# A change to a kernel

A Trainium2 kernel in Tile. Each change is traced through the code before it is run; then its result is given, and at the end why.

## The inputs

The reference program's inputs, by name, type and shape:

~~~text
L0_attn_x: float32 [1, 1024, 512]
L0_attn_Wq: float32 [4096, 512]
L0_attn_Wk: float32 [1024, 512]
L0_attn_Wv: float32 [1024, 512]
L0_attn_Wo: float32 [512, 4096]
L0_attn_q_norm_w: float32 [128]
L0_attn_k_norm_w: float32 [128]
L0_ffn_gate_w: int32 [512, 1792]
L0_ffn_gate_z: int32 [4, 1792]
L0_ffn_gate_s: float32 [4, 1792]
L0_ffn_up_w: int32 [512, 1792]
L0_ffn_up_z: int32 [4, 1792]
L0_ffn_up_s: float32 [4, 1792]
L0_ffn_down_w: int32 [1792, 512]
L0_ffn_down_z: int32 [14, 512]
L0_ffn_down_s: float32 [14, 512]
~~~

## The kernel

This version passes the check below. Lines that stand in the diff are not repeated here, as marked.

~~~python
import math
from contextlib import ExitStack
import numpy as np
import concourse.bass as bass
import concourse.tile as tile
from concourse import mybir
from concourse.masks import make_identity
from concourse._compat import with_exitstack
F32 = mybir.dt.float32
F32R = mybir.dt.float32r
F16 = mybir.dt.float16
BF16 = mybir.dt.bfloat16
I32 = mybir.dt.int32
AF = mybir.ActivationFunctionType
ALU = mybir.AluOpType
AX = mybir.AxisListType
PSUM = bass.MemoryType.PSUM
DRAM = bass.MemoryType.DRAM
P = 128
S = 1024
DM = 512
H = 32
HKV = 8
NH = 4
HD = 128
FF = 1792
NI = FF // P
NT = S // P
KT = DM // P
QB = 256
NQT = QB // P
MAGIC = 0x5F3759DF
Q_SCALE = 2.0**11
P_SCALE = 2.0**14
V_SCALE = 2.0**14
AV_LAG = 8
# ... lines 37 to 42 stand in the diff
def attention_gated_by_ffn_kernel(ctx, tc, x, gu_w, gu_z, gu_s, dn_w, dn_z, dn_s, wq, wkv, wo, qnw, knw, out):
    nc = tc.nc
    ve, se, ge, te, sp = nc.vector, nc.scalar, nc.gpsimd, nc.tensor, nc.sync
    const = ctx.enter_context(tc.tile_pool(name="const", bufs=1))
    dram = ctx.enter_context(tc.tile_pool(name="scratch", bufs=1, space=DRAM))
    psum = ctx.enter_context(tc.tile_pool(name="psum", bufs=2, space=PSUM))
    def ps2(name):
        return psum.tile([P, 2, 512], F32, tag="s", name=name)
    def ps1(tag, name):
        return psum.tile([P, 512], F32, tag=tag, name=name)
    def rsqrt_seed(v, y):
        ve.tensor_scalar(y.bitcast(I32), v.bitcast(I32), 1, None, ALU.logical_shift_right)
        ve.tensor_scalar(y.bitcast(I32), y.bitcast(I32), -1, MAGIC, ALU.mult, ALU.add)
    def rsqrt_steps(pool, v, y, name):
        t = pool.tile([P, v.shape[1]], F32, name=f"{name}_t")
        rsqrt_seed(v, y)
        yield
        for _ in range(3):
            ve.scalar_tensor_tensor(t, v, -0.5, y, ALU.mult, ALU.mult)
            ve.tensor_tensor(t, t, y, ALU.mult)
            yield
            ve.scalar_tensor_tensor(y, t, 1.5, y, ALU.add, ALU.mult)
            yield
    def split_r(src, hi, lo):
        se.copy(hi, src)
        ve.tensor_tensor(lo, src, hi.bitcast(F32), ALU.subtract)
    def mm3(ps, lhs, rhs, first, last):
        (lh, ll), (rh, rl) = lhs, rhs
        te.matmul(ps, lhsT=lh, rhs=rh, start=first, stop=False)
        te.matmul(ps, lhsT=lh, rhs=rl, start=False, stop=False)
        te.matmul(ps, lhsT=ll, rhs=rh, start=False, stop=last)
    ident = const.tile([P, P], F32, name="ident")
    make_identity(nc, ident)
    ones_bf = const.tile([P, P], BF16, name="ones_bf")
    ve.memset(ones_bf, 1.0)
    ones11 = const.tile([1, 1], F32, name="ones11")
    ve.memset(ones11, 1.0)
    rv = const.tile([P, HKV], F32, name="rv")
    wn = const.tile([P, HD], F32, name="wn")
    cs = const.tile([P, 1], F32, name="cs")
    rc = const.tile([P, 1], F32, name="rc")
    kd = [dram.tile([NT, P, 2 * HD], F16, name=f"kd{g}") for g in range(HKV)]
# ... lines 85 to 94 stand in the diff
    xtl = xp.tile([P, KT, S], F32R, name="xtl")
    wp = left.enter_context(tc.tile_pool(name="w", bufs=1))
    ffn = ExitStack()
    fp = ffn.enter_context(tc.tile_pool(name="ffn", bufs=1, side="right"))
    h = fp.tile([P, NI, S], F32, name="h")
    gp = ffn.enter_context(tc.tile_pool(name="gu", bufs=2, side="right"))
    gu_raw, gu_hl = {}, {}
    def gu_load(it):
        wi = gp.tile([P, KT, 256], I32, tag="wi", name=f"gui{it}")
# ... lines 104 to 125 stand in the diff
        cols = slice(tb * 512, tb * 512 + 512)
        for m in range(2):
            ws = slice(m * P, m * P + P)
            for j in range(KT):
                mm3(ps[:, m, :], (wh[:, j, ws], wl[:, j, ws]), (xth[:, j, cols], xtl[:, j, cols]), j == 0, j == KT - 1)
        return ps
    def gu_act(it, tb, ps):
        sg = gp.tile([P, 512], F32, tag="sg", name=f"sg{it}_{tb}")
        se.activation(sg, ps[:, 0, :], AF.Silu)
        ve.tensor_tensor(h[:, it, tb * 512 : tb * 512 + 512], sg, ps[:, 1, :], ALU.mult)
    mv = [const.tile([P, 2, 2], F32, name=f"mv{i}") for i in range(NT // 2)]
    rstd, xs, xn, xt_ps = {}, {}, {}, {}
    def ln_load(t):
        if t < NT // 2:
            xs[t] = gp.tile([P, DM], F32, tag="dsi" if t % 2 else "dzi", name=f"xs{t}")
        else:
            k = t - NT // 2
            xs[t] = h[:, NI - 2 + k // 2, (k % 2) * DM : (k % 2 + 1) * DM]
        sp.dma_start(xs[t], x[t * P : (t + 1) * P, :])
    def ln_stats(t):
        st = const.tile([P, 6], F32, tag="st", name=f"st{t}", bufs=2)
        ve.bn_stats(st, xs[t])
        ve.bn_aggr(mv[t // 2][:, t % 2, :], st)
    def ln_rstd(i):
        var = const.tile([P, 2], F32, tag="var", name=f"var{i}", bufs=2)
        ve.tensor_scalar(var, mv[i][:, :, 1], 1e-5, None, ALU.add)
        y = const.tile([P, 2], F32, name=f"rstd{i}")
        rstd[i] = y
        yield
        yield from rsqrt_steps(const, var, y, f"ln{i}")
    def ln_norm(t):
        xn[t] = gp.tile([P, DM], F32, tag="hl" if t % 2 else "hh", name=f"xn{t}")
        i = t // 2
        ve.tensor_scalar(xn[t], xs[t], mv[i][:, t % 2, 0:1], rstd[i][:, t % 2 : t % 2 + 1], ALU.subtract, ALU.mult)
    def ln_transpose(t):
        xt_ps[t] = ps1("o" if t % 2 else "m", f"xt_ps{t}").rearrange("p (j c) -> p j c", j=KT)
        src = xn[t].rearrange("p (c j) -> p j c", j=KT)
        for j in range(KT):
            te.transpose(xt_ps[t][:, j, :], src[:, j, :], ident)
# ... lines 165 to 171 stand in the diff
            if k in (1, 4):
                ln_stats(2 * a + 2 + (k == 4))
# ... lines 174 to 179 stand in the diff
        ln_load(t)
    gu_load(0)
# ... lines 182 to 195 stand in the diff
    gu_split(1)
    for t in range(4, NT):
        ln_split(t)
    gu_act(0, 0, ps)
    gu_act(1, 0, gu_products(1, 0))
    gu_load(2)
    gu_dequant(2)
# ... lines 203 to 216 stand in the diff
        tb, it = dn_steps[k]
        if it % 2 == 0:
            wi = gp.tile([P, 2, DM], I32, tag="wi", name=f"dni{k}")
            sp.dma_start(wi, dn_w[it * P : (it + 2) * P, :].rearrange("(t p) c -> p t c", p=P))
            wf = gp.tile([P, 2, DM], F32, tag="wf", name=f"dnf{k}")
            wh = gp.tile([P, 2, DM], F32R, tag="wh", name=f"dnh{k}")
            wl = gp.tile([P, 2, DM], F32R, tag="wl", name=f"dnl{k}")
            dn_raw["pair"] = (wi, wf, wh, wl)
        zi = gp.tile([P, DM], I32, tag="dzi", name=f"dnz{k}")
        si = gp.tile([P, DM], F32, tag="dsi", name=f"dns{k}")
        sp.dma_start(zi, dn_z[it].partition_broadcast(P))
        sp.dma_start(si, dn_s[it].partition_broadcast(P))
        dn_raw[k] = tuple(w[:, it % 2, :] for w in dn_raw["pair"]) + (zi, si)
    def dn_dequant(k):
        wi, wf, wh, wl, zi, si = dn_raw[k]
        ve.tensor_tensor(wf, wi, zi, ALU.subtract)
        ge.tensor_tensor(wf, wf, si, ALU.mult)
    def dn_split(k):
        tb, it = dn_steps[k]
        wi, wf, wh, wl, zi, si = dn_raw.pop(k)
        hh = gp.tile([P, 512], F32R, tag="hh", name=f"hh{k}")
        hl = gp.tile([P, 512], F32R, tag="hl", name=f"hl{k}")
# ... lines 239 to 306 stand in the diff
            if self.kind == "kv":
# ... lines 308 to 330 stand in the diff
                mm3(ps, (xth[:, j, rows], xtl[:, j, rows]), (self.wh[:, j, :], self.wl[:, j, :]), j == 0, j == KT - 1)
            se.copy(self.f[half][:, r], ps[:, : n * HD].rearrange("p (g d) -> p g d", g=n))
# ... lines 333 to 339 stand in the diff
                for i in range(2):
                    sp.dma_start(vd[2 * self.i + i][:, t, :], v16[:, i].rearrange("p a d -> p (a d)"))
        def inverse(self, half):
            m = HT * self.n
            a = fq.tile([P, m], F32, tag="ms", name=f"ms_{self.name}_{half}")
            y = fq.tile([P, m], F32, tag="inv", name=f"inv_{self.name}_{half}")
            w = fq.tile([P, m], F32, tag="nwt", name=f"nwt_{self.name}_{half}")
            ve.tensor_scalar(a, self.ss[half].rearrange("p t g -> p (t g)"), 1.0 / HD, 1e-6, ALU.mult, ALU.add)
            rsqrt_seed(a, y)
            for step in range(3):
                c = Q_SCALE if step == 2 and self.kind == "q" else 1.0
                ge.tensor_tensor(w, a, y, ALU.mult)
                ge.tensor_tensor(w, w, y, ALU.mult)
                ge.tensor_scalar(w, w, -0.5 * c, 1.5 * c, ALU.mult, ALU.add)
                ge.tensor_tensor(y, y, w, ALU.mult)
            self.inv[half] = y
        def normalize(self, t):
            half, r, n = t // HT, t % HT, self.n
            f = self.f[half][:, r]
            ib = self.inv[half][:, n * r : n * r + n].unsqueeze(2).to_broadcast([P, n, HD])
            ge.tensor_tensor(f, f, ib, ALU.mult)
        def halves(self, t):
            f = self.f[t // HT][:, t % HT]
            n = self.n
            if self.kind == "q":
                a16 = fq.tile([P, 2, n, HD], F16, tag="a16", name=f"q16_{self.i}_{t}", bufs=3)
                hi, lo = a16[:, 0], a16[:, 1]
            else:
                a16 = fq.tile([P, 2, 2, HD], F16, tag="a16", name=f"k16_{self.i}_{t}", bufs=3)
                hi, lo = a16[:, :, 0, :], a16[:, :, 1, :]
                ve.tensor_tensor(f, f, wn.unsqueeze(1).to_broadcast([P, 2, HD]), ALU.mult)
            ve.tensor_copy(hi, f)
            ve.tensor_tensor(lo, f, hi, ALU.subtract)
            tr = fq.tile([P, 2 * n, P], F16, tag="tr", name=f"tr_{self.name}_{t}", bufs=3)
            sp.dma_start_transpose(tr, a16.rearrange("p a g d -> p (a g d)"))
            if self.kind == "q":
                sp.dma_start(qd[self.i][t], tr.rearrange("p c t -> p (c t)"))
# ... lines 377 to 398 stand in the diff
            finishing.pop(0)()
    def queue_half(p, half):
        ts = range(half * HT, half * HT + HT)
        def first(t):
            p.inverse(half)
            p.normalize(t)
        def middle(t):
            p.normalize(t)
            p.halves(t - 1)
        finishing.append(lambda: first(ts[0]))
# ... lines 409 to 429 stand in the diff
    def load_group(g):
        kT[g] = ap1.tile([P, NT, 2, P], F16, tag="kT", name=f"kT{g}")
        sp.dma_start(kT[g].rearrange("p t a k -> p t (a k)"), kd[g].rearrange("t p c -> p t c"))
        vT[g] = ap1.tile([P, NT, 2, HD], F16, tag="vT", name=f"vT{g}")
        sp.dma_start(vT[g].rearrange("p t a d -> p t (a d)"), vd[g])
    def load_queries(g, qb):
        qT[g, qb] = ap1.tile([P, NQT, 2, NH, P], F16, tag="qT", name=f"qT{g}_{qb}")
        sp.dma_start(
# ... lines 438 to 448 stand in the diff
    def relative(u):
        g, qb, hh = units[u]
        w = QB * (qb + 1)
        trel[u] = ap1.tile([P, S], F32, tag="trel", name=f"trel{u}")
        ge.tensor_scalar(trel[u][:, S - w :], nrel[:, S - w :], rc, float(SLOPES[g * NH + hh]), ALU.mult, ALU.mult)
    s_ps, pf, rows16, p16, av_ps, op_ps, later = {}, {}, {}, {}, {}, {}, []
    def scores(u, qt):
        g, qb, hh = units[u]
        w = (NQT * qb + qt + 1) * P
        ps = ps2(f"s{u}_{qt}").rearrange("p a c -> p (a c)")
        q = qT[g, qb][:, qt]
        for c0 in range(0, w, 512):
            c1 = min(w, c0 + 512)
            kt = kT[g][:, c0 // P : c1 // P]
            mm3(ps[:, c0:c1], (q[:, 0, hh, :], q[:, 1, hh, :]), (kt[:, :, 0, :], kt[:, :, 1, :]), True, True)
        s_ps[u, qt] = ps[:, :w]
    def exponentials(u, qt):
        ps = s_ps.pop((u, qt))
        w = ps.shape[1]
# ... lines 468 to 474 stand in the diff
        pf[u, qt] = p.rearrange("p (t k) -> p t k", k=P)
    def split_hi(u, qt):
        least, total, inverse, scale = rows16[u]
        if qt == 0:
# ... lines 479 to 491 stand in the diff
        )
    def values(u, part):
        g, qb, hh = units[u]
        nk = NQT * (qb + 1)
        if part == 0:
            av_ps[u] = ps1("o", f"av{u}")[:, :QB]
        ps = av_ps[u]
        per = nk // NQT
        for kt in range(part * per, part * per + per):
            c0 = max(0, kt - NQT * qb) * P
            mm3(
                ps[:, c0:],
                (vT[g][:, kt, 0, :], vT[g][:, kt, 1, :]),
                (pT[u][:, kt, 0, c0:], pT[u][:, kt, 1, c0:]),
                kt == 0,
# ... lines 507 to 514 stand in the diff
    def heads_lo(u):
# ... lines 516 to 563 stand in the diff
        if done is not None:
            heads_hi(done)
        for stage, lag in ((exponentials, 1), (split_hi, NQT + 1), (split_lo, NQT + 2)):
            if at(n - lag):
                stage(*at(n - lag))
# ... lines 569 to 589 stand in the diff
    a = {n: np.asarray(v) for n, v in inputs.items()}
    gu = np.stack([a["L0_ffn_gate_w"].reshape(P, KT, NI, P), a["L0_ffn_up_w"].reshape(P, KT, NI, P)], axis=3)
    wq = a["L0_attn_Wq"].T.reshape(P, KT, HKV, NH * HD)
    wk = a["L0_attn_Wk"].T.reshape(P, KT, HKV // 2, 2 * HD)
    wv = a["L0_attn_Wv"].T.reshape(P, KT, HKV // 2, 2 * HD)
    def pairs(n):
        return np.stack([a[f"L0_ffn_gate_{n}"].reshape(KT, NI, P), a[f"L0_ffn_up_{n}"].reshape(KT, NI, P)], axis=2).reshape(KT, NI, 2 * P)
    laid = {
        "x": a["L0_attn_x"].reshape(S, DM),
        "gu_w": gu.transpose(2, 0, 1, 3, 4).reshape(NI, P, KT, 2 * P),
        "gu_z": pairs("z"),
        "gu_s": pairs("s"),
        "dn_w": a["L0_ffn_down_w"],
        "dn_z": a["L0_ffn_down_z"],
        "dn_s": a["L0_ffn_down_s"],
        "wq": wq.transpose(2, 0, 1, 3),
        "wkv": np.concatenate([wk, wv], axis=3).transpose(2, 0, 1, 3),
        "wo": a["L0_attn_Wo"].T,
        "qnw": a["L0_attn_q_norm_w"],
        "knw": a["L0_attn_k_norm_w"],
    }
    nc = bacc.Bacc("TRN2", target_bir_lowering=False, num_devices=1)
    arrays, args = {}, []
    for name, v in laid.items():
        v = np.ascontiguousarray(v)
        arrays[f"in_{name}"] = v
        args.append(nc.dram_tensor(f"in_{name}", v.shape, mybir.dt.from_np(v.dtype), kind="ExternalInput").ap())
    args.append(nc.dram_tensor("out_y", (S, DM), F32, kind="ExternalOutput").ap())
    ET = mybir.EngineType
    with tile.TileContext(nc) as tc, tc.manual_schedule(engines={ET.PE, ET.DVE, ET.Activation, ET.Pool}):
        attention_gated_by_ffn_kernel(tc, *args)
    r = run_bass_kernel_spmd(nc, [arrays], core_ids=[0])
    return np.asarray(r.results[0]["out_y"]).reshape(1, S, DM)
~~~

## The check

Each version is built for the chip and then run in the instruction-level simulator with its race detector on. The run must end, and the outputs must be finite and agree with the reference within bounds. A version can fail by a data race, a semaphore race, a deadlock, NaN or inf, wrong values, a read of memory that it has not written, or a refusal by the build. The simulator fills memory that was never written with NaN and refuses most reads of bytes that still belong to an earlier tile. Tile gives a tile its slot at its first write; tiles of one tag take their slots in the order in which the code first writes them, while other ready work may be reordered; a deadlock over slots is found when the kernel is built.

## Change 1, to the kernel above

~~~diff
--- before.py
+++ after.py
@@ -37,6 +37,7 @@
 PF_BUFS = 5
 P16_BUFS = 4
 PT_BUFS = 4
+EARLY = 4
 _START = 2 ** (-(2 ** (-(math.log2(H) - 3))))
 SLOPES = np.array([_START * _START**i for i in range(H)], dtype=np.float32)
 @with_exitstack
@@ -85,10 +86,6 @@
     vd = [dram.tile([P, NT, 2 * HD], F16, name=f"vd{g}") for g in range(HKV)]
     qd = [dram.tile([NT, P, 2 * NH * HD], F16, name=f"qd{g}") for g in range(HKV)]
     gd = dram.tile([NT, P, DM], F32, name="gd")
-    ap1 = ctx.enter_context(tc.tile_pool(name="attn1", bufs=2))
-    nrel = ap1.tile([P, S], F32, name="nrel", bufs=1)
-    ge.iota(nrel, pattern=[[-1, S]], base=S - P, channel_multiplier=1, allow_small_or_imprecise_dtypes=True)
-    ge.affine_select(nrel, nrel, pattern=[[-1, S]], compare_op=ALU.is_ge, fill=1e20, base=S - P, channel_multiplier=1)
     left = ExitStack()
     xp = left.enter_context(tc.tile_pool(name="xnT", bufs=1))
     xth = xp.tile([P, KT, S], F32R, name="xth")
@@ -104,22 +101,27 @@
         sp.dma_start(wi, gu_w[it])
         zi = gp.tile([P, 256], I32, tag="zi", name=f"guz{it}")
         si = gp.tile([P, 256], F32, tag="si", name=f"gus{it}")
-        for gr in range(KT):
-            rows = slice(gr * 32, gr * 32 + 32)
-            sp.dma_start(zi[rows, :], gu_z[gr, it].partition_broadcast(32))
-            sp.dma_start(si[rows, :], gu_s[gr, it].partition_broadcast(32))
+        sp.dma_start(zi, gu_z[:, it].unsqueeze(1).to_broadcast([KT, P // KT, 256]))
+        sp.dma_start(si, gu_s[:, it].unsqueeze(1).to_broadcast([KT, P // KT, 256]))
         gu_raw[it] = (wi, zi, si)
-    def gu_dequant(it):
-        wi, zi, si = gu_raw.pop(it)
-        wf = gp.tile([P, KT, 256], F32, tag="wf", name=f"guf{it}")
-        ve.tensor_tensor(wf, wi, zi.unsqueeze(1).to_broadcast([P, KT, 256]), ALU.subtract)
-        ge.tensor_tensor(wf, wf, si.unsqueeze(1).to_broadcast([P, KT, 256]), ALU.mult)
-        gu_raw[it] = wf
-    def gu_split(it):
-        wh = gp.tile([P, KT, 256], F32R, tag="wh", name=f"guh{it}")
-        wl = gp.tile([P, KT, 256], F32R, tag="wl", name=f"gul{it}")
-        split_r(gu_raw.pop(it), wh, wl)
-        gu_hl[it] = (wh, wl)
+    def gu_dequant(it, half=None):
+        wi, zi, si = gu_raw[it][:3]
+        if len(gu_raw[it]) == 3:
+            wf = gp.tile([P, KT, 256], F32, tag="wf", name=f"guf{it}")
+            gu_raw[it] += (wf,)
+        wf = gu_raw[it][3]
+        c = slice(0, 256) if half is None else slice(half * P, half * P + P)
+        shape = list(wf[:, :, c].shape)
+        ve.tensor_tensor(wf[:, :, c], wi[:, :, c], zi[:, c].unsqueeze(1).to_broadcast(shape), ALU.subtract)
+        ge.tensor_tensor(wf[:, :, c], wf[:, :, c], si[:, c].unsqueeze(1).to_broadcast(shape), ALU.mult)
+    def gu_split(it, half=None):
+        if it not in gu_hl:
+            wh = gp.tile([P, KT, 256], F32R, tag="wh", name=f"guh{it}")
+            wl = gp.tile([P, KT, 256], F32R, tag="wl", name=f"gul{it}")
+            gu_hl[it] = (wh, wl)
+        c = slice(0, 256) if half is None else slice(half * P, half * P + P)
+        wh, wl = gu_hl[it]
+        split_r(gu_raw[it][3][:, :, c], wh[:, :, c], wl[:, :, c])
     def gu_products(it, tb):
         wh, wl = gu_hl[it]
         ps = ps2(f"gu_ps{it}_{tb}")
@@ -165,7 +167,7 @@
     def ln_split(t):
         cols = slice(t * P, (t + 1) * P)
         split_r(xt_ps[t], xth[:, :, cols], xtl[:, :, cols])
-    def ln_pairs(a):
+    def ln_pairs(a, extra=None):
         for t in (2 * a, 2 * a + 1):
             ln_stats(t)
         for k, _ in enumerate(ln_rstd(a)):
@@ -174,6 +176,8 @@
         for k, _ in enumerate(ln_rstd(a + 1)):
             if k in (1, 4):
                 ln_norm(2 * a + (k == 4))
+            if k == 6 and extra:
+                extra()
         for t in (2 * a + 2, 2 * a + 3):
             ln_norm(t)
     for t in range(4):
@@ -182,14 +186,15 @@
     for t in range(4, NT):
         ln_load(t)
     gu_load(1)
-    ln_pairs(0)
-    gu_dequant(0)
+    ln_pairs(0, lambda: gu_dequant(0, 0))
+    gu_dequant(0, 1)
     for t in range(4):
         ln_transpose(t)
         ln_split(t)
-    gu_split(0)
+    gu_split(0, 0)
+    gu_split(0, 1)
+    gu_dequant(1)
     ln_pairs(2)
-    gu_dequant(1)
     ps = gu_products(0, 0)
     for t in range(4, NT):
         ln_transpose(t)
@@ -203,14 +208,6 @@
     gu_act(0, 1, gu_products(0, 1))
     gu_split(2)
     gu_act(1, 1, gu_products(1, 1))
-    for it in range(2, NI):
-        if it + 1 < NI:
-            gu_load(it + 1)
-            gu_dequant(it + 1)
-        gu_act(it, 0, gu_products(it, 0))
-        if it + 1 < NI:
-            gu_split(it + 1)
-        gu_act(it, 1, gu_products(it, 1))
     dn_raw, dn_hl = {}, {}
     dn_steps = [(tb, it) for tb in range(2) for it in range(NI)]
     def dn_load(k):
@@ -239,68 +236,52 @@
         split_r(h[:, it, tb * 512 : tb * 512 + 512], hh, hl)
         split_r(wf, wh, wl)
         dn_hl[k] = (hh, hl, wh, wl)
-    projections = []
-    for k in range(2):
-        dn_load(k)
-        dn_dequant(k)
-    dn_split(0)
-    nd = len(dn_steps)
-    for k, (tb, it) in enumerate(dn_steps):
-        if it == 0:
-            if tb:
-                pair = [ps2(f"dn_ps{tb}_{i}") for i in range(2)]
-                acc = [pair[i // 2][:, i % 2, :] for i in range(4)]
-            else:
-                acc = [ps1("o" if i % 2 else "m", f"dn_ps{tb}_{i}") for i in range(4)]
-        if k + 2 < nd:
-            dn_load(k + 2)
-            dn_dequant(k + 2)
-        if k + 1 < nd:
-            dn_split(k + 1)
-        hh, hl, wh, wl = dn_hl.pop(k)
-        for i in range(4):
-            c = slice(i * P, i * P + P)
-            mm3(acc[i], (hh[:, c], hl[:, c]), (wh, wl), it == 0, it == NI - 1)
-        if it == NI - 1:
-            for i in range(4):
-                go = gp.tile([P, DM], F32, tag="sg", name=f"go{tb}_{i}")
-                se.activation(go, acc[i], AF.Silu)
-                sp.dma_start(gd[tb * 4 + i], go)
-    ffn.close()
-    fq = ctx.enter_context(tc.tile_pool(name="finish", bufs=2, side="right"))
-    qp = left.enter_context(tc.tile_pool(name="qkv", bufs=1))
+    for it in range(2, NI):
+        if it + 1 < NI:
+            gu_load(it + 1)
+            gu_dequant(it + 1)
+        else:
+            for k in range(2):
+                dn_load(k)
+                dn_dequant(k)
+        gu_act(it, 0, gu_products(it, 0))
+        if it + 1 < NI:
+            gu_split(it + 1)
+        else:
+            dn_split(0)
+        gu_act(it, 1, gu_products(it, 1))
     HT = NT // 2
-    qwb = qp.tile([P, HD], F32, name="qwb")
-    kwb = qp.tile([P, HD], F32, name="kwb")
-    sp.dma_start(qwb, qnw.partition_broadcast(P))
-    sp.dma_start(kwb, knw.partition_broadcast(P))
-    wm = qp.tile([P, 1], F32, name="wm")
-    ve.tensor_tensor(wn, qwb, kwb, ALU.mult)
-    ve.tensor_reduce(wm, wn, AX.X, ALU.max, apply_absolute_value=True)
-    ve.tensor_scalar(wm, wm, 1e-5, None, ALU.max)
-    ve.tensor_scalar(cs, wm, 1.0 / (Q_SCALE * Q_SCALE * math.sqrt(HD)), None, ALU.mult)
-    ve.reciprocal(rc, cs)
-    ve.reciprocal(wm, wm)
-    ve.tensor_scalar(wn, wn, wm, -Q_SCALE, ALU.mult, ALU.mult)
+    qwb = wp.tile([P, HD], F32, name="qwb")
+    kwb = wp.tile([P, HD], F32, name="kwb")
+    wm = wp.tile([P, 1], F32, name="wm")
+    def norm_weights():
+        sp.dma_start(qwb, qnw.partition_broadcast(P))
+        sp.dma_start(kwb, knw.partition_broadcast(P))
+        ve.tensor_tensor(wn, qwb, kwb, ALU.mult)
+        ve.tensor_reduce(wm, wn, AX.X, ALU.max, apply_absolute_value=True)
+        ve.tensor_scalar(wm, wm, 1e-5, None, ALU.max)
+        ve.tensor_scalar(cs, wm, 1.0 / (Q_SCALE * Q_SCALE * math.sqrt(HD)), None, ALU.mult)
+        ve.reciprocal(rc, cs)
+        ve.reciprocal(wm, wm)
+        ve.tensor_scalar(wn, wn, wm, -Q_SCALE, ALU.mult, ALU.mult)
     class Projection:
         def __init__(self, k, kind, i):
             self.k, self.kind, self.i, self.name = k, kind, i, f"{kind}{i}"
             self.n = NH if kind == "q" else 2
-            self.pool = qp if k % 2 else wp
             self.f, self.ss, self.inv = {}, {}, {}
         def load(self):
-            self.raw = self.pool.tile([P, KT, 512], F32, tag="raw", name=f"w{self.name}")
+            self.raw = wp.tile([P, KT, 512], F32, tag="raw", name=f"w{self.name}", bufs=2)
             sp.dma_start(self.raw, (wq if self.kind == "q" else wkv)[self.i])
         def squares(self):
             if self.kind == "kv":
-                self.sq = qp.tile([P, KT, 256], BF16, tag="sq", name=f"sq{self.i}")
+                self.sq = wp.tile([P, KT, 256], BF16, tag="sq", name=f"sq{self.i}")
                 se.activation(self.sq, self.raw[:, :, 256:512], AF.Square)
         def norms(self):
             if self.kind == "kv":
                 pn = ps2(f"n2_ps{self.i}")[:, 0, :256]
                 for j in range(KT):
                     te.matmul(pn, lhsT=ones_bf, rhs=self.sq[:, j, :], start=j == 0, stop=j == KT - 1)
-                self.al = qp.tile([P, 256], F32, tag="al", name=f"al{self.i}")
+                self.al = wp.tile([P, 256], F32, tag="al", name=f"al{self.i}")
                 ve.tensor_scalar(self.al, pn, DM / V_SCALE**2, 1e-30, ALU.mult, ALU.max)
                 rsqrt_seed(self.al, self.al)
         def scale(self):
@@ -308,23 +289,23 @@
                 pr = ps2(f"al_ps{self.i}")[:, 0, 0:2]
                 for i in range(2):
                     te.matmul(pr[:, i : i + 1], lhsT=self.al[0:1, i * HD : (i + 1) * HD], rhs=ones11, start=True, stop=True)
-                ri = qp.tile([P, 2], F32, tag="ri", name=f"ri{self.i}")
+                ri = wp.tile([P, 2], F32, tag="ri", name=f"ri{self.i}")
                 ve.reciprocal(ri, pr)
                 ve.tensor_scalar(rv[:, 2 * self.i : 2 * self.i + 2], ri, 1.0 / P_SCALE, None, ALU.mult)
                 wv = self.raw[:, :, 256:512]
                 ve.tensor_tensor(wv, wv, self.al.unsqueeze(1).to_broadcast([P, KT, 256]), ALU.mult)
         def split(self, j):
             if j == 0:
-                self.wh = self.pool.tile([P, KT, 512], F32R, tag="wh", name=f"wh_{self.name}")
-                self.wl = self.pool.tile([P, KT, 512], F32R, tag="wl", name=f"wl_{self.name}")
+                self.wh = wp.tile([P, KT, 512], F32R, tag="wh", name=f"wh_{self.name}", bufs=2)
+                self.wl = wp.tile([P, KT, 512], F32R, tag="wl", name=f"wl_{self.name}", bufs=2)
             se.copy(self.wh[:, j], self.raw[:, j])
-            ge.tensor_tensor(self.wl[:, j], self.raw[:, j], self.wh[:, j].bitcast(F32), ALU.subtract)
+            ve.tensor_tensor(self.wl[:, j], self.raw[:, j], self.wh[:, j].bitcast(F32), ALU.subtract)
         def tile(self, t):
             n, half, r = self.n, t // HT, t % HT
             if r == 0:
                 self.f[half] = fq.tile([P, HT, n, HD], F32, tag="f", name=f"f_{self.name}_{half}", bufs=3)
                 self.ss[half] = fq.tile([P, HT, n], F32, tag="ss", name=f"ss_{self.name}_{half}", bufs=3)
-                self.jk = qp.tile([P, NH, HD], BF16, tag="jk", name=f"jk_{self.name}_{half}")
+                self.jk = wp.tile([P, NH, HD], BF16, tag="jk", name=f"jk_{self.name}_{half}")
             ps = ps1("o" if t % 2 else "m", f"ps_{self.name}_{t}")
             rows = slice(t * P, (t + 1) * P)
             for j in range(KT):
@@ -333,7 +314,7 @@
             for i in range(n):
                 se.activation(self.jk[:, i], ps[:, i * HD : (i + 1) * HD], AF.Square, accum_out=self.ss[half][:, r, i : i + 1])
             if self.kind == "kv":
-                v16 = qp.tile([P, 2, 2, HD], F16, tag="v16", name=f"v16_{self.i}_{t}", bufs=3)
+                v16 = wp.tile([P, 2, 2, HD], F16, tag="v16", name=f"v16_{self.i}_{t}", bufs=3)
                 vp = ps[:, 256:512].rearrange("p (g d) -> p g d", g=2)
                 se.copy(v16[:, :, 0, :], vp)
                 ve.tensor_tensor(v16[:, :, 1, :], vp, v16[:, :, 0, :], ALU.subtract)
@@ -377,22 +358,55 @@
             else:
                 for i in range(2):
                     sp.dma_start(kd[2 * self.i + i][t], tr[:, 2 * i : 2 * i + 2].rearrange("p c t -> p (c t)"))
+    projections = []
     for pr in range(HKV // 2):
         for kind, i in (("kv", pr), ("q", 2 * pr), ("q", 2 * pr + 1)):
             projections.append(Projection(len(projections), kind, i))
-    def prepare(p, t):
-        if t == 0:
-            p.load()
-        elif t == 1:
-            p.squares()
-        elif t == 2:
-            p.norms()
-        elif t == 3:
-            p.scale()
-        else:
-            p.split(t - 4)
-    for t in range(NT):
-        prepare(projections[0], t)
+    def prepare(k, t):
+        if k < len(projections):
+            p = projections[k]
+            if t == 0:
+                p.squares()
+            elif t == 1:
+                p.norms()
+            elif t == 2:
+                p.scale()
+            elif t < 7:
+                p.split(t - 3)
+    nd = len(dn_steps)
+    for k, (tb, it) in enumerate(dn_steps):
+        if it == 0:
+            if tb:
+                pair = [ps2(f"dn_ps{tb}_{i}") for i in range(2)]
+                acc = [pair[i // 2][:, i % 2, :] for i in range(4)]
+            else:
+                acc = [ps1("o" if i % 2 else "m", f"dn_ps{tb}_{i}") for i in range(4)]
+        if k + 2 < nd:
+            dn_load(k + 2)
+            dn_dequant(k + 2)
+        if k + 1 < nd:
+            dn_split(k + 1)
+        hh, hl, wh, wl = dn_hl.pop(k)
+        for i in range(4):
+            c = slice(i * P, i * P + P)
+            mm3(acc[i], (hh[:, c], hl[:, c]), (wh, wl), it == 0, it == NI - 1)
+        if k == 4:
+            projections[0].load()
+            projections[1].load()
+            norm_weights()
+        if k >= nd - 8:
+            prepare(0, k - nd + 8)
+        if it == NI - 1:
+            for i in range(4):
+                go = gp.tile([P, DM], F32, tag="sg", name=f"go{tb}_{i}")
+                se.activation(go, acc[i], AF.Silu)
+                sp.dma_start(gd[tb * 4 + i], go)
+    ffn.close()
+    fq = ctx.enter_context(tc.tile_pool(name="finish", bufs=2, side="right"))
+    ap1 = ctx.enter_context(tc.tile_pool(name="attn1", bufs=2, side="right"))
+    nrel = ap1.tile([P, S], F32, name="nrel", bufs=1)
+    ge.iota(nrel, pattern=[[-1, S]], base=S - P, channel_multiplier=1, allow_small_or_imprecise_dtypes=True)
+    ge.affine_select(nrel, nrel, pattern=[[-1, S]], compare_op=ALU.is_ge, fill=1e20, base=S - P, channel_multiplier=1)
     finishing = []
     def finish_step():
         if finishing:
@@ -409,21 +423,8 @@
         for t in ts[1:]:
             finishing.append(lambda t=t: middle(t))
         finishing.append(lambda: p.halves(ts[-1]))
-    for k, p in enumerate(projections):
-        for t in range(NT):
-            if k + 1 < len(projections):
-                prepare(projections[k + 1], t)
-            p.tile(t)
-            finish_step()
-            if len(finishing) > HT:
-                finish_step()
-            if t % HT == HT - 1:
-                queue_half(p, t // HT)
-    left.close()
-    ap2 = ctx.enter_context(tc.tile_pool(name="attn2", bufs=2))
-    y = ap2.tile([P, NT, DM], F32, name="y", bufs=1)
     NB = S // QB
-    units = [(g, qb, hh) for g in range(HKV) for qb in range(NB) for hh in range(NH)]
+    units = [(g, qb, hh) for g in range(HKV) for qb in reversed(range(NB)) for hh in range(NH)]
     kT, vT, qT, woh, wol = {}, {}, {}, {}, {}
     trel, pT, oT, wor = {}, {}, {}, {}
     state = {}
@@ -438,11 +439,11 @@
             qT[g, qb].rearrange("p t a g q -> p t (a g q)"), qd[g][qb * NQT : (qb + 1) * NQT].rearrange("t p c -> p t c")
         )
     def load_wo(g, i):
-        wor[g, i] = ap2.tile([P, DM], F32, tag="wor", name=f"wor{g}_{i}", bufs=2)
+        wor[g, i] = late[0].tile([P, DM], F32, tag="wor", name=f"wor{g}_{i}", bufs=2)
         sp.dma_start(wor[g, i], wo[(g * NH + i) * HD : (g * NH + i + 1) * HD, :])
     def split_wo(g, i):
-        woh[g, i] = ap2.tile([P, DM], F32R, tag="woh", name=f"woh{g}_{i}", bufs=5)
-        wol[g, i] = ap2.tile([P, DM], F32R, tag="wol", name=f"wol{g}_{i}", bufs=5)
+        woh[g, i] = late[0].tile([P, DM], F32R, tag="woh", name=f"woh{g}_{i}", bufs=5)
+        wol[g, i] = late[0].tile([P, DM], F32R, tag="wol", name=f"wol{g}_{i}", bufs=5)
         raw = wor.pop((g, i))
         se.copy(woh[g, i], raw)
         ge.tensor_tensor(wol[g, i], raw, woh[g, i].bitcast(F32), ALU.subtract)
@@ -468,7 +469,7 @@
         if qt == 0:
             rows16[u] = [ap1.tile([P, NQT], F32, tag=f"row{k}", name=f"row{k}_{u}", bufs=4) for k in range(4)]
         least, total, inverse, scale = rows16[u]
-        p = ap2.tile([P, S], F32, tag="pf", name=f"pf{u}_{qt}", bufs=PF_BUFS)[:, :w]
+        p = ap1.tile([P, S], F32, tag="pf", name=f"pf{u}_{qt}", bufs=PF_BUFS)[:, :w]
         c = slice(qt, qt + 1)
         ve.tensor_tensor_reduce(p, ps, trel[u][:, S - w :], cs, 3e38, ALU.add, ALU.min, least[:, c])
         se.activation(p, p, AF.Exp, bias=least[:, c], scale=-1.0, accum_out=total[:, c])
@@ -479,13 +480,13 @@
             ve.reciprocal(inverse, total)
             ve.tensor_scalar(scale, inverse, P_SCALE, None, ALU.mult)
         nk = pf[u, qt].shape[1]
-        p16[u, qt] = ap2.tile([P, NT, 2, P], F16, tag="p16", name=f"p16_{u}_{qt}", bufs=P16_BUFS)[:, :nk]
+        p16[u, qt] = ap1.tile([P, NT, 2, P], F16, tag="p16", name=f"p16_{u}_{qt}", bufs=P16_BUFS)[:, :nk]
         se.activation(p16[u, qt][:, :, 0, :], pf[u, qt], AF.Copy, scale=scale[:, qt : qt + 1])
     def split_lo(u, qt):
         p, h16 = pf.pop((u, qt)), p16.pop((u, qt))
         nk = p.shape[1]
         if qt == 0:
-            pT[u] = ap2.tile([P, NT, 2, QB], F16, tag="pT", name=f"pT{u}", bufs=PT_BUFS)
+            pT[u] = late[0].tile([P, NT, 2, QB], F16, tag="pT", name=f"pT{u}", bufs=PT_BUFS)
         ve.scalar_tensor_tensor(h16[:, :, 1, :], p, rows16[u][3][:, qt : qt + 1], h16[:, :, 0, :], ALU.mult, ALU.subtract)
         sp.dma_start_transpose(
             pT[u][:, :nk, :, qt * P : qt * P + P].rearrange("p t a q -> p (t a) q"), h16.rearrange("p t a k -> p (t a k)")
@@ -507,8 +508,8 @@
                 kt == nk - 1,
             )
     def heads_hi(u):
-        oh = ap2.tile([P, QB], F32R, tag="oh", name=f"oh{u}", bufs=9)
-        ol = ap2.tile([P, QB], F32R, tag="ol", name=f"ol{u}", bufs=9)
+        oh = late[0].tile([P, QB], F32R, tag="oh", name=f"oh{u}", bufs=9)
+        ol = late[0].tile([P, QB], F32R, tag="ol", name=f"ol{u}", bufs=9)
         g = units[u][0]
         se.activation(oh, av_ps[u], AF.Copy, scale=rv[:, g : g + 1])
         oT[u] = (oh, ol)
@@ -516,48 +517,59 @@
         oh, ol = oT[u]
         g = units[u][0]
         ve.scalar_tensor_tensor(ol, av_ps.pop(u), rv[:, g : g + 1], oh.bitcast(F32), ALU.mult, ALU.subtract)
+    def block(b):
+        return units[b * NH][:2]
+    nb = len(units) // NH
     def out_proj(b, i, part):
-        g, qb = divmod(b, NB)
         if part == 0:
-            op_ps[b, i] = ps1("m", f"op{b}_{i}")
+            op_ps[b, i] = last_ps[:, i, :] if b == nb - 1 else ps1("m", f"op{b}_{i}")
         oh, ol = oT[b * NH + part]
+        g = block(b)[0]
         cols = slice(i * P, i * P + P)
         mm3(op_ps[b, i], (oh[:, cols], ol[:, cols]), (woh[g, part], wol[g, part]), part == 0, part == NH - 1)
+    gates = {}
+    def gate_and_residual(b):
+        g, qb = block(b)
+        gx = fq.tile([P, 2, NQT, DM], F32, tag="f", name=f"gx{qb}", bufs=3)
+        t0 = qb * NQT
+        sp.dma_start(gx[:, 0], gd[t0 : t0 + NQT].rearrange("t p c -> p t c"))
+        sp.dma_start(gx[:, 1], x[t0 * P : (t0 + NQT) * P, :].rearrange("(t p) c -> p t c", p=P))
+        gates[b] = gx
+        for i in range(NQT):
+            ge.tensor_tensor(y_[0][:, t0 + i, :], y_[0][:, t0 + i, :], gx[:, 0, i], ALU.mult)
+            ge.tensor_tensor(y_[0][:, t0 + i, :], y_[0][:, t0 + i, :], gx[:, 1, i], ALU.add)
     def accumulate(b, i):
-        g, qb = divmod(b, NB)
+        g, qb = block(b)
         ps = op_ps.pop((b, i))
         t = qb * NQT + i
+        yt = y_[0][:, t, :]
         if g == 0:
-            ve.tensor_copy(y[:, t, :], ps)
+            ve.tensor_copy(yt, ps)
+        elif g < HKV - 1:
+            ve.tensor_tensor(yt, yt, ps, ALU.add)
         else:
-            ve.tensor_tensor(y[:, t, :], y[:, t, :], ps, ALU.add)
-        if g == HKV - 1:
-            gt = ap2.tile([P, DM], F32, tag="wor", name=f"gt{t}", bufs=2)
-            xt = ap2.tile([P, DM], F32, tag="xt", name=f"xt{t}", bufs=1)
-            sp.dma_start(gt, gd[t])
-            sp.dma_start(xt, x[t * P : (t + 1) * P, :])
-            ve.tensor_tensor(gt, gt, y[:, t, :], ALU.mult)
-            ve.tensor_tensor(gt, gt, xt, ALU.add)
+            gt = gates[b][:, 0, i]
+            ve.tensor_tensor(gt, gt, ps, ALU.mult)
+            ve.tensor_tensor(gt, gt, yt, ALU.add)
             sp.dma_start(out[t * P : (t + 1) * P, :], gt)
     order = [(u, qt) for u in range(len(units)) for qt in range(NQT)]
     nn, BS = len(order), NH * NQT
+    late, y_ = [], []
     def at(n):
         return order[n] if 0 <= n < nn else None
-    load_group(0)
-    load_queries(0, 0)
-    relative(0)
-    for n in range(nn + AV_LAG + BS + 2):
+    def step(n):
+        nonlocal last_ps
         if n < nn:
             u, qt = order[n]
             g, qb, hh = units[u]
             if qt == 0 and u + 1 < len(units):
                 relative(u + 1)
             if qt == 0 and hh == 1:
-                if qb + 1 < NB:
-                    load_queries(g, qb + 1)
+                if qb:
+                    load_queries(g, qb - 1)
                 elif g + 1 < HKV:
                     load_group(g + 1)
-                    load_queries(g + 1, 0)
+                    load_queries(g + 1, NB - 1)
             scores(u, qt)
         done = at(n - AV_LAG - 1)
         done = done[0] if done and done[1] == NQT - 1 else None
@@ -569,21 +581,56 @@
         if done is not None:
             heads_lo(done)
         b, r = divmod(n - AV_LAG - BS - 2, BS)
-        if 0 <= b < len(units) // NH and r % NH == NH - 1:
+        if 0 <= b < nb - 1 and r % NH == NH - 1:
             accumulate(b, r // NH)
         finish_step()
         if at(n - AV_LAG):
             values(*at(n - AV_LAG))
         m = n - AV_LAG - BS - 1
         b, r = divmod(m, BS)
-        if 0 <= b < len(units) // NH:
+        if 0 <= b < nb - 1:
             out_proj(b, *divmod(r, NH))
+        if done is not None and done // NH == nb - 1:
+            if done % NH == 0:
+                last_ps = ps2("op_last")
+            for i in range(NQT):
+                out_proj(nb - 1, i, done % NH)
+                if done % NH == NH - 1:
+                    accumulate(nb - 1, i)
+        b, r = divmod(n - AV_LAG, BS)
+        if r == 0 and nb - NB <= b < nb:
+            gate_and_residual(b)
         w, r = divmod(m + 8, NB * BS)
         if 0 <= w < HKV and r < 4:
             load_wo(w, r)
         w, r = divmod(m + 2, NB * BS)
         if 0 <= w < HKV and r < 4:
             split_wo(w, r)
+    last_ps = None
+    early = 0
+    for k, p in enumerate(projections):
+        if k + 2 < len(projections):
+            projections[k + 2].load()
+        if k == len(projections) - 1:
+            load_group(0)
+            load_queries(0, NB - 1)
+            relative(0)
+        for t in range(NT):
+            prepare(k + 1, t)
+            p.tile(t)
+            finish_step()
+            if len(finishing) > HT:
+                finish_step()
+            if t % HT == HT - 1:
+                queue_half(p, t // HT)
+            if k == len(projections) - 1 and t >= NT - EARLY:
+                step(early)
+                early += 1
+    left.close()
+    late.append(ctx.enter_context(tc.tile_pool(name="attn2", bufs=2)))
+    y_.append(late[0].tile([P, NT, DM], F32, name="y", bufs=1))
+    for n in range(early, nn + AV_LAG + 2):
+        step(n)
 def kernel(**inputs):
     import concourse.bacc as bacc
     from concourse.bass_utils import run_bass_kernel_spmd
~~~

### Trace

1. Hunks in order.
- `EARLY = 4` is added.
- `ap1`, `nrel`, the iota and the affine_select leave the top and return on the right side after `ffn.close()`.
- `gu_load`: eight row-group DMAs become two broadcast DMAs into `zi` and `si`.
- `gu_dequant`/`gu_split` take an optional half of 128 columns; tags `wf`, `wh`, `wl` are kept.
- `ln_pairs` gets an `extra` hook at k == 6; the prologue is reordered.
- The gate/up loop moves down, and its last trip starts `dn_load(0)`, `dn_load(1)` and `dn_split(0)`.
- Projection tiles move to `wp`: `raw`, `wh`, `wl` with bufs=2, others with bufs=1 or 3. The `wl` subtraction moves to VectorE.
- `prepare` takes an index; projection 0 is prepared inside the down loop at `k >= nd - 8`.
- Units run qb in reverse; `pf` and `p16` go to `ap1`, `pT`, `oh`, `ol`, `wo*`, `y` to `late[0]`.
- The last block's output projection uses `ps2("op_last")`, tag `s`; gate and residual go through tag `f`.
- The main loop becomes `step(n)`, with four steps run during the last projection.

2. Row mapping of `gu_z[:, it].unsqueeze(1).to_broadcast([KT, P // KT, 256])`. Source element (gr, r, c) flattens to row 32*gr + r, the row the old `rows` slice addressed. Source shape [4, 32, 256] meets destination [128, 256], with equal element counts. Whether `dma_start` takes unequal shapes of equal count is not settled by the printed lines, and the Trainium skill does not say.

3. Halved dequantisation. `gu_dequant(0, 0)` adds `wf` to the tuple, and `gu_dequant(0, 1)` finds length 4 and reuses it. `ln_rstd` yields once, then `rsqrt_steps` yields 1 + 3*2 = 7 times, so k runs 0..7 and k == 6 is reached. Both column halves are written before `gu_split(0, 0)` and `gu_split(0, 1)`. Every column of `wh` and `wl` is therefore written before `gu_products(0, 0)`.

4. Last gate/up trip, it = 13. `dn_load(0)` takes a `wi` slot after gui13, so it needs gui12 released, and that was consumed by `gu_dequant(12)`. `dn_split(0)` takes `wh` from guh12, whose products came in the trip before. It reads `h[:, 0, 0:512]`, written by `gu_act(0, 0, ...)`. No stuck slot here.

5. SBUF during the FFN, per partition. Left: `xth` + `xtl` 32768, `wp` about 57408 (raw, wh, wl at 16384 each; sq 2048, al 1024, jk 1024, v16 3072, two weights 1024, small ones 64). Right: `h` 57344 and `gp` 2*28672 = 57344. Sum 204864, and the constants are near 1920, giving 206784. The Trainium skill's SBUF page gives about 208 KiB usable, so about 6,000 bytes remain.

6. Down loop and PSUM. The pool has bufs=2. Tag `s` is `[P, 2, 512]` F32, two banks per slot, hence four banks; `o` and `m` hold two each. All eight are spoken for, and `s` has exactly two slots. `dn_steps` has 2*14 = 28 entries, so nd = 28.
- k = 0, tb 0: `acc` is four `o`/`m` tiles. `s` is free.
- k = 13: it == 13, those four are read by `se.activation(go, acc[i], AF.Silu)` and released.
- k = 14, tb 1, it 0: `pair = [ps2(f"dn_ps{tb}_{i}") for i in range(2)]`. The first `mm3` into `acc[0]` writes pair[0] and `acc[2]` writes pair[1]. Both `s` slots are now taken.

7. When is the pair released? Its accessors include `mm3(acc[i], ..., it == 0, it == NI - 1)` for k = 14..27, and the Silu reads under `if it == NI - 1`, which for tb 1 means k = 27. So both slots stay held until after the k = 27 matmuls.

8. Does anything ask for tag `s` in between? `if k >= nd - 8: prepare(0, k - nd + 8)` starts at k = 20. There t = 0 gives `p.squares()`, ScalarE and SBUF only. At k = 21, t = 1 gives `p.norms()`. Projection 0 is `("kv", pr)`, so the `kind == "kv"` branch runs: `pn = ps2(f"n2_ps{self.i}")[:, 0, :256]`, followed by `te.matmul(pn, lhsT=ones_bf, ...)`. That is a third `s` tile, first written at k = 21. At k = 22 `p.scale()` asks for a fourth, `al_ps0`.

9. Could the scheduler delay the n2_ps0 matmul past k = 27? The build runs under `tc.manual_schedule(engines={ET.PE, ET.DVE, ET.Activation, ET.Pool})`, and PE is among those held to the written order. The n2_ps0 matmul stands before the k = 22..27 `mm3` calls on PE. It needs a slot of `dn_ps1_0` or `dn_ps1_1`. That slot is released by Silu at k = 27, which needs the k = 27 matmuls, which stand behind the n2_ps0 matmul. The cycle closes. In the old code every `prepare` call stood after the down loop, where the pair had been released.

10. Could free order on PE undo it? Even with PE reordered, VectorE order also binds. `ve.tensor_scalar(self.al, pn, ...)` at k = 21 precedes the subtractions of `dn_split` at k = 22 onward, written by `split_r` with `ve.tensor_tensor`. Those feed the later `hl` and `wl` that the closing matmuls read. So the cycle also runs through VectorE.

11. Remaining places, briefly. Early steps 0..3: `split_lo` has lag NQT + 2 = 4, so `late[0]` is first needed at n = 4, after its append. `load_wo` gets m + 8 = n - 9, giving w = -1 before n = 9. The last block's `ps2("op_last")` comes at done = 124, n = 258; the last scores are at n = 255 and their exponentials at 256, so a slot is free there. The final n is nn + 9 = 265, which covers `accumulate(30, 1)` at 265 and the last block's at 264. `gate_and_residual(b)` at 8b + 8 follows the g = 6 accumulate, at 8b - 7 at the latest. Its fourth `f` tile comes at 8b + 32, after the first one's use at 8b + 25.

12. Projection slots: `raw` for k + 2 reuses raw k, whose last split was in the loop before; `wh` behaves alike. These hold.

13. Weighing: the DMA shape question is open but unproven. The `s` tag cycle is certain on the printed lines: three live tiles on two slots, with the releasing reader behind the waiting writer on in-order queues. It needs no timing and would be found when the kernel is built. The forecast is a deadlock over PSUM slots at k = 21 of the down loop.

Verdict before the run: it deadlocks (chance of passing: 3 in 100).

### Result

The version deadlocked.

~~~text
DeadlockException: Deadlock detected!
Tile wq1_2089 (needed by I-2090, InstDMACopy from kernel.py::274) is waiting for a slot of tag 'raw' of pool 'w' (bufs=2); all of that tag's slots are held by wkv0_1425, wq0_1427.
Tile n2_ps0_1902 (needed by I-1903, InstMatmult from kernel.py::283) is waiting for a slot of tag 's' of pool 'psum' (bufs=2); all of that tag's slots are held by dn_ps1_0_1686, dn_ps1_1_1687.
Tile dnz26_1980 (needed by I-1982, InstDMACopy from kernel.py::224) is waiting for a slot of tag 'dzi' of pool 'gu' (bufs=2); all of that tag's slots are held by dnz24_1916, dnz25_1947.
Tile dns26_1981 (needed by I-1983, InstDMACopy from kernel.py::225) is waiting for a slot of tag 'dsi' of pool 'gu' (bufs=2); all of that tag's slots are held by dns24_1917, dns25_1948.
Tile hh24_1953 (needed by I-1955, InstTensorCopy from kernel.py::68) is waiting for a slot of tag 'hh' of pool 'gu' (bufs=2); all of that tag's slots are held by hh22_1884, hh23_1922.
If the tiles on a line above must be live at the same time, raise bufs= for their tag or give some of them another tag.
  line 666, in kernel: with tile.TileContext(nc) as tc, tc.manual_schedule(engines={ET.PE, ET.DVE, ET.Activation, ET.Pool}):
~~~

## Trying a fix

Steps 6 to 9 found it: n2_ps0_1902 waits for tag 's' (bufs=2), held by dn_ps1_0_1686 and dn_ps1_1_1687. The raw, dzi, dsi and hh lines follow. Exchanging the accumulators' tags leaves both slots to `norms` and `scale` and keeps the early preparation.

~~~diff
--- before.py
+++ after.py
@@ -377,5 +377,5 @@
     for k, (tb, it) in enumerate(dn_steps):
         if it == 0:
-            if tb:
+            if tb == 0:
                 pair = [ps2(f"dn_ps{tb}_{i}") for i in range(2)]
                 acc = [pair[i // 2][:, i % 2, :] for i in range(4)]
~~~

With tb 0 on 's', its pair follows the reads by `gu_act(13, 1)` and is freed by Silu at k = 13. With tb 1 on 'm' and 'o', n2_ps0 and al_ps0 find both 's' slots free; Silu at k = 27 frees the others before `p.tile(0)`. PSUM stays at eight banks and SBUF is unchanged. The remaining risk is a fault in the early steps or the last block, which the deadlock kept from running. Chance of passing: 85 in 100.

The patched version passed the check.

The run confirms the exchange for the simulator's check; the patched version was not run on a chip. The patch cures the fault and keeps the early preparation. It gives up an overlap at each end of the down loop: the third and fourth accumulators of tb = 0, which share the pair's second tile, now wait for the reads in `gu_act(13, 1)`, while the pair's first tile needs only those in `gu_act(13, 0)`; and the first projection tiles wait for the Silus at k = 27. The printed lines show no other place to mend.

## Why change 1 failed

Tile holds a slot until the tile's last accessor. A request for a new slot closes a cycle when all of that tag's slots are held, the request's own engine is kept in order and, for each of those slots, the last accessor that would free it is, or depends on, an instruction written behind that request on that engine. The rule comes from the code's two buffers per tag and its `manual_schedule` line. Before change 1 every `prepare` call stood after the loop and `ffn.close()`, where the pair's last readers were already written.

On a chip. The build stops while the instructions are being ordered, so no program exists and nothing reaches a chip.

The trace in hindsight. The forecast was right, and steps 6 to 9 decided it. The recount agrees: 204864 bytes in step 5, yields k = 0..7 in step 3, n = 258, 264 and 265 in step 11. Step 9 rested on a reading of `manual_schedule`, which the message's last line fits. Step 2's doubt about unequal DMA shapes is settled for the check, since the patched version keeps those two DMAs. The PE-reordered case of step 10 was not run.

To carry over. When work is moved to a place where tiles are still held, such as a loop with accumulators in PSUM, count the slots of each tag it asks for against the tiles still open there. Check whether the last accessor that frees a slot is, or depends on, an instruction written behind the new request on the request's own engine, where that engine is kept in written order.
